# A change to a kernel

A Trainium2 kernel in raw Bass. Each change is traced through the code before it is run; then its result is given, and at the end why.

## The inputs

The reference program's inputs, by name, type and shape:

~~~text
L0_attn_hidden_states: float32 [2, 1024, 1024]
L0_attn_Wqkv: float32 [3072, 1024]
L0_attn_q_ln_w: float32 [1024]
L0_attn_q_ln_b: float32 [1024]
L0_attn_k_ln_w: float32 [1024]
L0_attn_k_ln_b: float32 [1024]
L0_attn_Wout: float32 [1024, 1024]
L0_ffn_weight_real: float32 [1024, 1024]
L0_ffn_bias: float32 [1024]
~~~

## The kernel

This version passes the check below. Parts that the changes do not touch are left out, as marked.

~~~python
from contextlib import ExitStack
import concourse.bass as bass
from concourse import mybir
F32, F16, BF16, U16 = mybir.dt.float32, mybir.dt.float16, mybir.dt.bfloat16, mybir.dt.uint16
ALU = mybir.AluOpType
ACT = mybir.ActivationFunctionType
AX = mybir.AxisListType.X
P = 128
BATCH, SEQ, DM = 2, 1024, 1024
HEADS, DH = 32, 32
TOK = BATCH * SEQ
NT = TOK // P
KT = DM // P
QT = SEQ // P
HALF = 512
LN_EPS = 1e-5
CLIP = 8.0
SX = 256.0
SW = 256.0
GH = 4
NG = HEADS // GH
GROUPS = BATCH * NG
RING = 2
def ready(n, ring=RING):
    return n + 1 + ring
def slot_free(n):
    return n + 1
def stored(j):
    return 16 * j + 16
def tile_loop(eng, step):
    step(0, 0, 0, first=True)
    with eng.Fori(0, NT // 2 - 1) as it:
        step(it * 2 + 1, 1, it)
        step(it * 2 + 2, 0, it + 1)
    step(NT - 1, 1, NT // 2 - 1)
def staggered_loop(eng, step):
    for t in range(2):
        step(t, t, 0, t)
    with eng.Fori(1, NT // 2 - 1) as it:
        for p in range(2):
            step(it * 2 + p, p, it, None)
    for t in range(NT - 2, NT):
        step(t, t % 2, t // 2, t)
def build_program(nc, x, wqkv_t, wout_t, wffn_t, ffn_bias, q_w, q_b, k_w, k_b,
                  ident_h, ident_b, mask_nat, mask_tr, q_fill, k_fill, k_extra, out):
    q_scr = nc.dram_tensor("q_scr", [HEADS, 2 * DH, TOK], F16, kind="Internal").ap()
    k_scr = nc.dram_tensor("k_scr", [HEADS, 2 * DH, TOK], F16, kind="Internal").ap()
    v_scr = nc.dram_tensor("v_scr", [NT, P, HEADS * DH], F32, kind="Internal").ap()
    s_scr = nc.dram_tensor("s_scr", [2 * GROUPS, GH, HALF], F32, kind="Internal").ap()
    r_scr = nc.dram_tensor("r_scr", [2 * GROUPS, GH, HALF], F32, kind="Internal").ap()
    base_scr = nc.dram_tensor("base_scr", [NT, P, DM], F32, kind="Internal").ap()
    ctx = ExitStack()
    with ctx:
        WORDS = 52864
        arena = ctx.enter_context(nc.sbuf_tensor("arena", [P, WORDS], F32))
        small = ctx.enter_context(nc.sbuf_tensor("small", [P, 288], F32))
        def f32(at, n):
            return arena[:, at:at + n]
        def f16(at, n):
            return arena[:, at:at + n // 2].bitcast(F16)
# ... lines 61 to 66 left out
        START = at
# ... lines 68 to 96 left out
        STACKS = 3
# ... lines 98 to 100 left out
        PSLOTS = 4
        PW = GH * HALF
# ... lines 103 to 105 left out
        vg = [f32(at + s * DM, DM).rearrange("p (t j d) -> p t j d", t=QT, j=GH) for s in range(2)]; at += 2 * DM
        os_sb = [f32(at + s * DM, DM).rearrange("p (a q) -> p a q", a=2) for s in range(2)]; at += 2 * DM
        rb = [os_sb[s][:, 1, :] for s in range(2)]
        ot_at = [W1_AT + s * DM for s in range(12)] + [at + s * DM for s in range(2)]
        at += 2 * DM
        assert at <= W0_AT and W1_AT + 12 * DM <= stack_at[0]
        ot_at += [vst_at + s * DM for s in range(2)]
        ot = [f16(a, 2 * SEQ).rearrange("p (s t) -> p s t", s=2) for a in ot_at]
# ... lines 114 to 134 left out
        ps = ctx.enter_context(nc.psum_tensor("ps", [P, 8, HALF], F32))
        def banks(b, n):
            return ps[:, b:b + n, :].rearrange("p b n -> p (b n)")
        def bank16(b):
            return ps[:, b, :].bitcast(F16)
        def sem(name):
            return ctx.enter_context(nc.semaphore(name))
# ... lines 142 to 148 left out
        t_st = [sem(f"t_st{s}") for s in range(2)]
        v_st = [sem(f"v_st{s}") for s in range(2)]
        v_ld = [sem(f"v_ld{s}") for s in range(2)]
        stack_ld = [sem(f"stack_ld{s}") for s in range(STACKS)]
# ... lines 153 to 158 left out
        r_ld = sem("r_ld")
# ... lines 160 to 197 left out
        add_done = sem("add_done")
        pv_done = sem("pv_done")
        o_out = sem("o_out")
        s_out = sem("s_out")
        rec_done = sem("rec_done")
        on_done = sem("on_done")
        oh_done = sem("oh_done")
        ol_done = sem("ol_done")
# ... lines 206 to 210 left out
        F, Q, K, V, WO = range(5)
        LNQ = {Q: "q", K: "k"}
        PIECES = []
        for j in range(GH):
            PIECES += [(j, [(0, 0, P, 0), (1, 0, 2 * P, P)]), (j, [(2, 0, 3 * P, 0)]), (j, [(3, 0, 4 * P, 0)])]
        NA = len(PIECES)
# ... lines 217 to 220 left out
        ROWB, ROWA = 2, NA + 3
        ITEMS = len(PIECES) + 2
        RB = 3
        NATB, TRB, O_BANK, S_BANK = (4, 5, 6), (7, 0, 1), 2, 3
        CHUNKS = [(0, t) for t in range(QT // 2)] + [(1, t) for t in range(QT)]
        NC = len(CHUNKS)
        QB_END = (QT // 2 - 1, NC - 1)
        def span(c):
            qb, t = CHUNKS[c]
            at = max(0, P * t - HALF * qb)
            return qb, t, at, HALF - at
        NATS = [4, 3, 3, 2, 5, 4, 4, 4, 5, 4, 2, 2]
        assert sum(NATS) == ITEMS
        PV_AFTER = {(1, 0): [-2], (2, 0): [-1], (2, 3): [0], (4, 2): [1], (5, 2): [2], (6, 2): [3],
                    (7, 1): [4], (8, 1): [5], (8, 3): [6], (10, 0): [7, 8], (11, 2): [9]}
        def due(c, j):
            return sum(NATS[:c]) + NATS[c] * (j + 1) // GH
        DIRECT = [qb == 0 or t == 0 for qb, t in CHUNKS]
        ADDS = QT - 2
        def adds_for(k):
            n, (qb, t) = k // NC, CHUNKS[k % NC]
            return ADDS * n + (max(1, t - 1) if qb == 1 and t > 0 else 0)
        V_FIRST = NT - 4
        def use(s, pos):
            return ITEMS * s + pos - (1 if s or pos > ROWB else 0)
        def piece_at(pos):
            return PIECES[pos - (pos > ROWB) - (pos > ROWA)]
        def due_in_v(t, k):
            return (ITEMS * ((t - V_FIRST) * (KT - 1) + k + 1)) // ((NT - V_FIRST) * (KT - 1))
        def blk_no(n, qb):
            return 2 * n + qb
        def need(eng, s, v):
            if v > 0:
                eng.wait_ge(s, v)
        SCALE = float(DH) ** -0.5
# ... lines 256 to 268 left out
        def stack_loaded(n):
            return 16 * 7 * (n // STACKS + 1)
        def load_vg(eng, n):
            b, g = n // NG, n % NG
            eng.dma_start(vg[n % 2].rearrange("p t j d -> p t (j d)"),
                          v_scr[b * QT:(b + 1) * QT, :, g * GH * DH:(g + 1) * GH * DH]
                          .rearrange("t p c -> p t c")).then_inc(v_ld[n % 2], 16)
        block = ctx.enter_context(nc.Block())
        @block.sync
        def _(sp):
            def load_x(t, p, j):
                sp.wait_ge(xn_done, slot_free(t))
                sp.dma_start(xc[p], x[bass.ds(t * P, P), :]).then_inc(x_ld[p], 16)
            def load_w(blk, t, p, j):
                sp.wait_ge(w_hi, slot_free(t + NT * (blk - 1)))
                sp.wait_ge(w_lo, slot_free(t + NT * (blk - 1)))
                sp.dma_start(stage[p], w_src[blk][bass.ds(j * P, P), p * HALF:(p + 1) * HALF])\
                  .then_inc(w_ld[p], 16)
            def store_base(t, p):
                sp.wait_ge(mm_out, ready(t))
                sp.dma_start(base_scr[bass.ds(t, 1), :, :].rearrange("o p n -> p (o n)"), fb[p])\
                  .then_inc(base_st[p], 16)
# ... lines 291 to 319 left out
            def store_v(t, p):
                sp.wait_ge(mm_out, ready(t + NT * V))
                sp.dma_start(v_scr[bass.ds(t, 1), :, :].rearrange("o p n -> p (o n)"),
                             vst[p]).then_inc(v_st[p], 16)
            def row_a_in(n):
                sp.wait_ge(nat_out, use(n, ROWA) + 1 + RB)
                sp.dma_start(qs[n % STACKS][P - 1:P, 0], row_a[n % 2][0:16, :]).then_inc(rowa_ld, 16)
            def row_b_in(n):
                sp.wait_ge(nat_out, (use(n + 1, ROWB) if n < GROUPS - 1 else use(GROUPS, 0)) + 1 + RB)
                sp.dma_start(qs[n % STACKS][P - 1:P, 1], row_b[n % 2][0:16, :]).then_inc(rowb_ld, 16)
            def sums_out(m):
                sp.wait_ge(s_out, m + 1)
                sp.dma_start(s_scr[m], os_sb[m % 2][0:P:DH, 1, :]).then_inc(s_st, 16)
                sp.wait_ge(s_st, 16 * (m + 1))
                need(sp, rec_done, m - 1)
                sp.dma_start(rin[m % 2], s_scr[m].rearrange("j (a q) -> (j a) q", q=16)).then_inc(s_ld, 16)
            def recips_in(m):
                sp.wait_ge(rec_done, m + 1)
                sp.dma_start(r_scr[m].rearrange("j (a q) -> (j a) q", q=16), rout[m % 2]).then_inc(r_st, 16)
                sp.wait_ge(r_st, 16 * (m + 1))
                need(sp, on_done, m - 1)
                for j in range(GH):
                    sp.dma_start(rb[m % 2][j * DH:(j + 1) * DH, :], r_scr[m, j].partition_broadcast(DH))\
                      .then_inc(r_ld, 16)
            def load_base(t, p):
                need(sp, c_out, t - 1)
                sp.dma_start(basec[p], base_scr[t]).then_inc(base_ld[p], 16)
                sp.dma_start(xres[p], x[t * P:(t + 1) * P, :]).then_inc(base_ld[p], 16)
            def store_out(t, p):
                sp.wait_ge(c_out, t + 1)
                sp.dma_start(out[t * P:(t + 1) * P, :], outc[p]).then_inc(out_st[p], 16)
            for t in range(2):
                load_w(WO, t, t, 0)
            for s in range(2):
                sp.wait_ge(t_st[s], stored(NT))
            for s in range(STACKS):
                sp.dma_start(qs[s][3 * DH:P].rearrange("p a j t -> p (a j t)"), q_fill).then_inc(fill_ld, 16)
# ... lines 357 to 359 left out
                load_stack(sp, n)
            store_v(0, 0)
            for t in range(2, NT):
                load_w(WO, t, t % 2, t // 2)
                store_v(t - 1, 1 - t % 2)
            row_a_in(0)
            store_v(NT - 1, 1)
            sp.wait_ge(mm_done, NT * 4)
            for n in range(2):
                for s in range(2):
                    sp.wait_ge(v_st[s], stored(QT // 2))
                load_vg(sp, n)
            for n in range(GROUPS):
                row_b_in(n)
                if n > 0:
                    sums_out(blk_no(n - 1, 1))
                    if n == 1:
                        for s in range(2):
                            sp.wait_ge(v_st[s], stored(NT // 2))
                    if n < GROUPS - 1:
                        load_vg(sp, n + 1)
                    if n + 2 < GROUPS:
                        sp.wait_ge(st_done, NC * GH * n)
                        load_stack(sp, n + 2)
                if n < GROUPS - 1:
                    row_a_in(n + 1)
                if n > 0:
                    recips_in(blk_no(n - 1, 1))
                sums_out(blk_no(n, 0))
                recips_in(blk_no(n, 0))
            sp.wait_ge(st_done, NC * GH * (GROUPS - 2))
            for t in range(2):
                load_base(t, t)
            sp.wait_ge(st_done, NC * GH * (GROUPS - 1))
            sp.dma_start(bias, ffn_bias.partition_broadcast(P)).then_inc(bias_ld, 16)
            sums_out(blk_no(GROUPS - 1, 1))
            recips_in(blk_no(GROUPS - 1, 1))
            for t in range(2, NT):
                load_base(t, t % 2)
                store_out(t - 2, t % 2)
            for t in range(NT - 2, NT):
                store_out(t, t % 2)
            for p in range(2):
                sp.wait_ge(out_st[p], 16 * (NT // 2))
        @block.gpsimd
        def _(pool):
            for s in (rstd_done, lo_done):
                pool.sem_inc(s, RING)
            for col, value in ((expo, -0.5), (eps_x, LN_EPS), (eps_qk, LN_EPS * (SX * SW) ** 2),
                               (plus_sx, SX), (minus_sx, -SX)):
                nc.gpsimd.memset(col, value).then_inc(setup, 1)
            pool.wait_ge(setup, 5)
            def variance_plus(g, p, eps):
                pool.wait_ge(stats, ready(g))
                nc.gpsimd.tensor_tensor(var_eps[p], mv[p][:, 1:2], eps, ALU.add).then_inc(ve_done, 1)
                pool.wait_ge(ve_done, g + 1)
            def f_step(t, p):
                variance_plus(t, p, eps_x)
                nc.gpsimd.tensor_tensor(plain[p], var_eps[p], expo, ALU.pow).then_inc(pow_done, 1)
                pool.wait_ge(pow_done, t + 1)
                pool.wait_ge(xn_done, slot_free(t))
                nc.gpsimd.tensor_tensor(minus[p], plain[p], minus_sx, ALU.mult)
                nc.gpsimd.tensor_tensor(rs[p], plain[p], plus_sx, ALU.mult).then_inc(nb_part, 1)
                pool.wait_ge(nb_part, t + 1)
                nc.gpsimd.tensor_tensor(nb[p], mv[p][:, 0:1], minus[p], ALU.mult).then_inc(rstd_done, 1)
            for t in range(2):
                f_step(t, t)
            for j in range(1, KT // 2):
                pool.wait_ge(abs_done, j + 1)
                if j > 1:
                    pool.wait_ge(asump_done, j - 1)
                nc.gpsimd.tensor_tensor(asum[0], wf[0] if j == 1 else asum[0], wf[j], ALU.add)\
                  .then_inc(asump_done, 1)
            with pool.Fori(1, NT // 2) as i:
                for p in range(2):
                    f_step(i * 2 + p, p)
            for blk in (Q, K):
                def qk_step(t, p, j, first=False):
                    g, q = t + NT * blk, t + NT * (blk - 1)
                    variance_plus(g, p, eps_qk)
                    pool.wait_ge(u_done, slot_free(q))
                    nc.gpsimd.tensor_tensor(rs[p], var_eps[p], expo, ALU.pow).then_inc(rstd_done, 1)
                    pool.wait_ge(hi_done, ready(q))
                    nc.gpsimd.tensor_tensor(qhl[p][:, :, 1, :],
                                            u[p].rearrange("p (h d) -> p h d", h=HEADS),
                                            qhl[p][:, :, 0, :], ALU.subtract).then_inc(lo_done, 1)
                tile_loop(pool, qk_step)
            def o_norm(n, qb):
                m = blk_no(n, qb)
                pool.wait_ge(r_ld, 16 * GH * (m + 1))
                o = os_sb[m % 2][:, 0, :]
                nc.gpsimd.tensor_tensor(o, o, rb[m % 2], ALU.mult).then_inc(on_done, 1)
            def o_low(n, qb):
                m = blk_no(n, qb)
                pool.wait_ge(oh_done, m + 1)
                part = [ot[n][:, s, qb * HALF:(qb + 1) * HALF] for s in range(2)]
                nc.gpsimd.tensor_tensor(part[1], os_sb[m % 2][:, 0, :], part[0], ALU.subtract).then_inc(ol_done, 1)
            def add_in(n, c):
                qb, t, at, w = span(c)
                k = n * NC + c
                pool.wait_ge(exp_done, GH * (k + 1))
                if t == 2:
                    need(pool, pv_done, n * NC)
                need(pool, add_done, adds_for(k) - 1)
                former = p32[(k - 1) % PSLOTS] if t == 2 else acc[:, :, at:HALF]
                nc.gpsimd.tensor_tensor(acc[:, :, at:HALF], former, p32[k % PSLOTS][:, :, 0:w], ALU.add)\
                  .then_inc(add_done, 1)
            for n in range(GROUPS):
                for c in range(NC):
                    if not DIRECT[c] and CHUNKS[c][1] > 1:
                        add_in(n, c)
                    if n > 0:
                        if c == 0:
                            o_norm(n - 1, 0)
                        if c == 2:
                            o_low(n - 1, 0)
                        if c == 6:
                            o_norm(n - 1, 1)
                        if c == 9:
                            o_low(n - 1, 1)
            for qb in range(2):
                o_norm(GROUPS - 1, qb)
                o_low(GROUPS - 1, qb)
            pool.wait_ge(bias_ld, 16)
            for t in range(NT):
                p = t % 2
                pool.wait_ge(base_ld[p], 32 * (t // 2 + 1))
                nc.gpsimd.tensor_tensor(basec[p], basec[p], xres[p], ALU.add).then_inc(xres_done, 1)
                pool.wait_ge(xres_done, t + 1)
                nc.gpsimd.tensor_tensor(basec[p], basec[p], bias, ALU.add).then_inc(resid_done, 1)
        @block.scalar
        def _(act):
            for s in (w_hi, xn_done, xh_done, xth_out, hi_done, qt_out):
                act.sem_inc(s, RING)
            for s in (*t_st, *v_st):
                act.sem_inc(s, 16)
            def split_hi(blk, t, p, j):
                act.wait_ge(w_ld[p], j * 16 + (16 * KT * (blk - 1) + 16))
                nc.scalar.activation(wsl[blk % 2][:, bass.ds(j, 1), 0, p * HALF:(p + 1) * HALF]
                                     .rearrange("p o n -> p (o n)"), stage[p], ACT.Copy, scale=SW)\
                  .then_inc(w_hi, 1)
            def xt_high(t, p):
                act.wait_ge(xt_done, ready(t))
                nc.scalar.activation(xnt[:, bass.ds(t, 1), :, 0, :].rearrange("p o k c -> p (o k) c"),
                                     bank16(4 + 2 * p).rearrange("p (k t) -> p k t", k=KT), ACT.Copy)\
                  .then_inc(xth_out, 1)
            def normalize_x(t, p, j):
                act.wait_ge(x_ld[p], j * 16 + 16)
                act.wait_ge(rstd_done, ready(t))
                act.wait_ge(xl_done, slot_free(t))
                nc.scalar.activation(u[p], xc[p], ACT.Identity, bias=nb[p], scale=rs[p])\
                  .then_inc(xn_done, 1)
                act.wait_ge(xn_done, ready(t))
                act.wait_ge(xt_done, slot_free(t))
                nc.scalar.activation(xh[p], u[p], ACT.Copy).then_inc(xh_done, 1)
            for t in range(2):
                normalize_x(t, t, 0)
            for j in range(KT):
                act.wait_ge(wf_ld[j], 16)
                nc.scalar.activation(wsl[F][:, j, 0, :], wf[j], ACT.Sign).then_inc(sign_done, 1)
            xt_high(0, 0)
            act.wait_ge(asump_done, KT // 2 - 1)
            act.wait_ge(asumv_done, KT // 2 - 1)
            for t in range(2):
                split_hi(Q, t, t, 0)
            with act.Fori(1, NT // 2) as j:
                for p in range(2):
                    xt_high(j * 2 + p - 1, 1 - p)
                    split_hi(Q, j * 2 + p, p, j)
                    normalize_x(j * 2 + p, p, j)
            xt_high(NT - 1, 1)
            def turn_out(scr, q, t, p, stores):
                act.wait_ge(qt_done, ready(q))
                act.wait_ge(t_st[p], stored(stores))
                half = HEADS // 4
                for c in range(2):
                    ins = nc.scalar.activation(
                        tbuf[p][:, c * half:(c + 1) * half, :],
                        bank16(4 + 2 * p + c).rearrange("p (j t) -> p j t", t=P), ACT.Copy)
                ins.then_inc(qt_out, 1)
                act.wait_ge(qt_out, ready(q))
                dst = scr.rearrange("h r t -> (h r) t").rearrange("(j p) t -> p j t", p=P)
                act.dma_start(dst[:, :, bass.ds(t * P, P)], tbuf[p]).then_inc(t_st[p], 16)
            for s in range(2):
                act.wait_ge(base_st[s], stored(NT // 2))
            for blk in (Q, K):
                act.wait_ge(mm_done, NT * blk)
                def qk_step(t, p, j, first=False):
                    q = t + NT * (blk - 1)
                    split_hi(blk + 1, t, p, j)
                    if not first:
                        before = (j if p else j - 1) + NT // 2 * (blk - 1)
                        turn_out({Q: q_scr, K: k_scr}[blk], q - 1, t - 1, 1 - p, before)
                    elif blk == K:
                        turn_out(q_scr, NT - 1, NT - 1, 1, NT // 2 - 1)
                    act.wait_ge(u_done, ready(q))
                    act.wait_ge(qt_done, slot_free(q))
                    nc.scalar.activation(qhl[p][:, :, 0, :],
                                         u[p].rearrange("p (h d) -> p h d", h=HEADS),
                                         ACT.Copy).then_inc(hi_done, 1)
                tile_loop(act, qk_step)
            act.wait_ge(mm_done, NT * V)
            for t in range(NT):
                p, j = t % 2, t // 2
                split_hi(WO, t, p, j)
                if t == 0:
                    turn_out(k_scr, 2 * NT - 1, NT - 1, 1, NT - 1)
            def exps(n, c, j):
                k = n * NC + c
                x = GH * k + j
                w = span(c)[3]
                if j == 0:
                    need(act, pv_done, k - PSLOTS + 1)
                    need(act, add_done, adds_for(k - PSLOTS))
                act.wait_ge(st_done, x + 1)
                nc.scalar.activation(p32[k % PSLOTS][:, j, 0:w], ps[:, TRB[x % RB], 0:w],
                                     ACT.Exp, scale=SCALE).then_inc(exp_done, 1)
            def os_copy(n, qb):
                m = blk_no(n, qb)
                act.wait_ge(pv_done, n * NC + QB_END[qb] + 1)
                need(act, ol_done, m - 1)
                nc.scalar.activation(os_sb[m % 2][:, 0, :], ps[:, O_BANK, :], ACT.Copy).then_inc(o_out, 1)
                nc.scalar.activation(os_sb[m % 2][:, 1, :], ps[:, S_BANK, :], ACT.Copy).then_inc(s_out, 1)
            def o_high(n, qb):
                m = blk_no(n, qb)
                act.wait_ge(on_done, m + 1)
                nc.scalar.activation(ot[n][:, 0, qb * HALF:(qb + 1) * HALF], os_sb[m % 2][:, 0, :], ACT.Copy)\
                  .then_inc(oh_done, 1)
            act.wait_ge(mm_done, NT * 4)
            act.wait_ge(w_lo, ready(NT * 4 - 1))
            for s in range(2):
                act.wait_ge(v_st[s], stored(NT // 2))
            for n in range(GROUPS):
                for c in range(NC):
                    for j in range(GH):
                        exps(n, c, j)
                        if n > 0:
                            if (c, j) == (0, 3):
                                o_high(n - 1, 0)
                            if (c, j) == (2, 0):
                                os_copy(n - 1, 1)
                            if (c, j) == (8, 1):
                                o_high(n - 1, 1)
                        if (c, j) == (6, 2):
                            os_copy(n, 0)
            o_high(GROUPS - 1, 0)
            os_copy(GROUPS - 1, 1)
            o_high(GROUPS - 1, 1)
        @block.vector
        def _(dve):
            for s in (w_lo, stats, xl_done, xtl_out, mm_out, u_done):
                dve.sem_inc(s, RING)
            dve.sem_inc(nat_out, RB)
            for s in base_st:
                dve.sem_inc(s, 16)
            nc.vector.memset(ones_w, SW).then_inc(ones_v, 1)
            nc.vector.memset(ones, 1.0).then_inc(ones_set, 1)
            def split_lo(blk, t, p, j):
                dve.wait_ge(w_hi, ready(t + NT * (blk - 1)))
                part = [wsl[blk % 2][:, bass.ds(j, 1), s, p * HALF:(p + 1) * HALF]
                        .rearrange("p o n -> p (o n)") for s in range(2)]
                nc.vector.scalar_tensor_tensor(part[1], stage[p], SW, part[0], ALU.mult, ALU.subtract)\
                  .then_inc(w_lo, 1)
            def statistics(g, p, between):
                for c in range(2):
                    ins = nc.vector.bn_stats(bst[p][:, 6 * c:6 * c + 6], xc[p][:, c * HALF:(c + 1) * HALF])
                ins.then_inc(bn_part, 1)
                dve.wait_ge(bn_part, g + 1)
                dve.wait_ge(rstd_done, slot_free(g))
                between()
                nc.vector.bn_aggr(mv[p], bst[p]).then_inc(stats, 1)
            def f_out(t, p, j):
                dve.wait_ge(mm_done, t + 1)
                dve.wait_ge(base_st[p], stored(j))
                nc.vector.tensor_tensor(fb[p], banks(2 * p, 2), alpha, ALU.mult).then_inc(mm_out, 1)
            def xt_low(t, p):
                dve.wait_ge(xt_done, ready(t))
                nc.vector.tensor_copy(xnt[:, bass.ds(t, 1), :, 1, :].rearrange("p o k c -> p (o k) c"),
                                      bank16(5 + 2 * p).rearrange("p (k t) -> p k t", k=KT))\
                  .then_inc(xtl_out, 1)
            def x_low(t, p):
                dve.wait_ge(xh_done, ready(t))
                nc.vector.tensor_tensor(xl[p], u[p], xh[p], ALU.subtract).then_inc(xl_done, 1)
            def f_step(t, p, j, last=False):
                xt_low(t - 1, 1 - p)
                if last:
                    split_lo(Q, t, p, j)
                else:
                    dve.wait_ge(x_ld[1 - p], (j + p) * 16 + 16)
                    statistics(t + 1, 1 - p, lambda: split_lo(Q, t, p, j))
                x_low(t, p)
                f_out(t - 2, p, j - 1)
            for t in range(2):
                dve.wait_ge(x_ld[t], 16)
                statistics(t, t, lambda: None)
            for t in range(2):
                x_low(t, t)
            xt_low(0, 0)
            for j in range(KT):
                dve.wait_ge(sign_done, j + 1)
                nc.vector.scalar_tensor_tensor(wf[j], wf[j], -1.0, wf[j], ALU.mult, ALU.max)\
                  .then_inc(abs_done, 1)
                if j == KT // 2:
                    dve.wait_ge(x_ld[0], 32)
                    statistics(2, 0, lambda: None)
            for j in range(KT // 2 + 1, KT):
                dve.wait_ge(abs_done, j + 1)
                if j > KT // 2 + 1:
                    dve.wait_ge(asumv_done, j - KT // 2 - 1)
                nc.vector.tensor_tensor(asum[1], wf[KT // 2] if j == KT // 2 + 1 else asum[1], wf[j],
                                        ALU.add).then_inc(asumv_done, 1)
            for t in range(2):
                split_lo(Q, t, t, 0)
            dve.wait_ge(alpha_sum, 1)
            nc.vector.tensor_scalar(alpha, banks(2, 2), 1.0 / (DM * SX), None, ALU.mult)\
              .then_inc(alpha_set, 1)
            dve.wait_ge(alpha_set, 1)
            with dve.Fori(1, NT // 2 - 1) as j:
                for p in range(2):
                    f_step(j * 2 + p, p, j)
            f_step(NT - 2, 0, NT // 2 - 1)
            f_step(NT - 1, 1, NT // 2 - 1, last=True)
            xt_low(NT - 1, 1)
            for p in range(2):
                f_out(NT - 2 + p, p, NT // 2 - 1)
            def clipped(g, p, dst):
                dve.wait_ge(mm_done, g + 1)
                lim = CLIP * SX * SW
                nc.vector.tensor_scalar(dst[p], banks(2 * p, 2), lim, -lim, ALU.min, ALU.max)\
                  .then_inc(mm_out, 1)
            dve.wait_ge(xn_done, ready(NT - 1))
            dve.wait_ge(bc_ld, 16 * 4)
            for blk in (Q, K):
                def qk_step(t, p, j, first=False):
                    g, q = t + NT * blk, t + NT * (blk - 1)
                    w, b = ln_w[LNQ[blk]], ln_b[LNQ[blk]]
                    clipped(g, p, xc)
                    dve.wait_ge(mm_out, ready(g))
                    statistics(g, p, lambda: split_lo(blk + 1, t, p, j))
                    dve.wait_ge(rstd_done, ready(g))
                    dve.wait_ge(lo_done, slot_free(q))
                    nc.vector.scalar_tensor_tensor(u[p], xc[p], mv[p][:, 0:1], w, ALU.subtract, ALU.mult)\
                      .then_inc(uw_done, 1)
                    dve.wait_ge(uw_done, q + 1)
                    nc.vector.scalar_tensor_tensor(u[p], u[p], rs[p], b, ALU.mult, ALU.add)\
                      .then_inc(u_done, 1)
                tile_loop(dve, qk_step)
            def maxima(s, pos):
                j, parts = piece_at(pos)
                dve.wait_ge(nat_done, use(s, pos) + 1)
                for i, key, width, col in parts:
                    at = j * 4 + (i if i < 4 else 16 + i - 4 if key == 0 else 32 + i - 4)
                    ins = nc.vector.tensor_reduce(negm[s % 2][:, at:at + 1],
                                                  ps[:, NATB[use(s, pos) % RB], col:col + width],
                                                  AX, ALU.max, negate=True)
                ins.then_inc(nat_out, 1)
            def both_halves(n):
                dve.wait_ge(nat_out, use(n, ITEMS - 1) + 1 + RB)
                nc.vector.tensor_tensor(negm[n % 2][:, 16:32], negm[n % 2][:, 16:32], negm[n % 2][:, 32:48],
                                        ALU.min).then_inc(negm_done, 1)
            def row_out(n, at, row, loads):
                dve.wait_ge(nat_done, at + 1)
                need(dve, loads, 16 * (n - 1))
                nc.vector.tensor_copy(row[n % 2][0:16, :], bank16(NATB[at % RB])[0:16, 0:P]).then_inc(nat_out, 1)
            def nat_item(s, pos):
                if pos == ROWB:
                    if s > 0:
                        row_out(s - 1, use(s, ROWB), row_b, rowb_ld)
                elif pos == ROWA:
                    row_out(s, use(s, ROWA), row_a, rowa_ld)
                else:
                    maxima(s, pos)
                    if pos == ITEMS - 1:
                        both_halves(s)
            for t in range(NT):
                p, j = t % 2, t // 2
                if t >= V_FIRST:
                    for pos in range(due_in_v(t, -1), due_in_v(t, KT - 2)):
                        nat_item(0, pos)
                dve.wait_ge(v_st[p], stored(j))
                clipped(t + NT * V, p, vst)
                split_lo(WO, t, p, j)
            def recips(n, qb):
                m = blk_no(n, qb)
                dve.wait_ge(s_ld, 16 * (m + 1))
                need(dve, r_st, 16 * (m - 1))
                nc.vector.reciprocal(rout[m % 2], rin[m % 2]).then_inc(rec_done, 1)
            dve.wait_ge(v_st[1], stored(NT // 2))
            for n in range(GROUPS):
                for pos in range(ITEMS):
                    if n < GROUPS - 1:
                        nat_item(n + 1, pos)
                    elif pos == 0:
                        row_out(n, use(GROUPS, 0), row_b, rowb_ld)
                    if pos == 16 and n > 0:
                        recips(n - 1, 1)
                    if pos == 31:
                        recips(n, 0)
            def c_out_step(t, p):
                dve.wait_ge(c_done, t + 1)
                dve.wait_ge(resid_done, t + 1)
                need(dve, out_st[p], 16 * (t // 2))
                nc.vector.scalar_tensor_tensor(outc[p], banks(4 + 2 * p, 2), 1.0 / (SX * SW), basec[p],
                                               ALU.mult, ALU.add).then_inc(c_out, 1)
            recips(GROUPS - 1, 1)
            c_out_step(0, 0)
            for t in range(1, NT):
                c_out_step(t, t % 2)
        @block.tensor
        def _(pe):
            for s in (xt_done, qt_done):
                pe.sem_inc(s, RING)
            pe.wait_ge(const_ld, 16 * 4)
            def turn_x(t, p):
                pe.wait_ge(xl_done, ready(t))
                pe.wait_ge(xth_out, slot_free(t))
                pe.wait_ge(xtl_out, slot_free(t))
                for c, part in enumerate((xh[p], xl[p])):
                    for k in range(KT):
                        ins = nc.tensor.transpose(bank16(4 + 2 * p + c)[:, k * P:(k + 1) * P],
                                                  part[:, k * P:(k + 1) * P], idh)
                ins.then_inc(xt_done, 1)
            def product(dst, lhs, wparts, passes, between=None):
                order = [(a, b) for a in range(2) for b in range(2) if (a, b) in passes]
                for k in range(KT):
                    for a, b in order:
                        for c in range(2):
                            ins = nc.tensor.matmul(dst[c], lhs(k, a),
                                                   wparts[:, k, b, c * HALF:(c + 1) * HALF],
                                                   start=(k == 0 and (a, b) == order[0]),
                                                   stop=(k == KT - 1 and (a, b) == order[-1]))
                    if between and k < KT - 1:
                        between(k)
                return ins
            THREE = ((0, 0), (0, 1), (1, 0))
            TWO = ((0, 0), (1, 0))
            def block_product(blk, t, p, between=None):
                pe.wait_ge(mm_out, slot_free(t + NT * blk))
                product([ps[:, 2 * p + c, :] for c in range(2)],
                        lambda k, a: xnt[:, bass.ds(t, 1), k, a, :].rearrange("p o c -> p (o c)"),
                        wsl[blk % 2], TWO if blk == F else THREE, between).then_inc(mm_done, 1)
            def f_product(t, p):
                pe.wait_ge(xth_out, ready(t))
                pe.wait_ge(xtl_out, ready(t))
                block_product(F, t, p)
            for t in range(2):
                turn_x(t, t)
            pe.wait_ge(sign_done, KT)
            f_product(0, 0)
            pe.wait_ge(ones_set, 1)
            pe.wait_ge(asump_done, KT // 2 - 1)
            pe.wait_ge(asumv_done, KT // 2 - 1)
            for c in range(2):
                for s in range(2):
                    ins = nc.tensor.matmul(ps[:, 2 + c, :], ones, asum[s][:, c * HALF:(c + 1) * HALF],
                                           start=(s == 0), stop=(s == 1))
            ins.then_inc(alpha_sum, 1)
            turn_x(2, 0)
            pe.wait_ge(alpha_set, 1)
            f_product(1, 1)
            with pe.Fori(1, NT // 2 - 1) as j:
                for p in range(2):
                    turn_x(j * 2 + p + 1, 1 - p)
                    f_product(j * 2 + p, p)
            turn_x(NT - 1, 1)
            f_product(NT - 2, 0)
            f_product(NT - 1, 1)
            def turn_qk(q, p):
                pe.wait_ge(lo_done, ready(q))
                pe.wait_ge(qt_out, slot_free(q))
                for m in range(HEADS // 2):
                    src = qhl[p][:, 2 * m:2 * m + 2, :, :].rearrange("p h s d -> p (h s d)")
                    ins = nc.tensor.transpose(bank16(4 + 2 * p + m // 8)[:, (m % 8) * P:(m % 8 + 1) * P],
                                              src, idh)
                ins.then_inc(qt_done, 1)
            for blk in (Q, K):
                pe.wait_ge(w_lo, ready(NT * blk - 1))
                def step(t, p, j, first=False):
                    block_product(blk, t, p)
                    if blk == K or not first:
                        turn_qk(t + (NT * (blk - 1) - 1), 1 - p)
                tile_loop(pe, step)
            def maxima(s, pos):
                j, parts = piece_at(pos)
                q, k = qs[s % STACKS], ks[s % STACKS]
                pe.wait_ge(nat_out, use(s, pos) + 1)
                for i, key, width, col in parts:
                    dst = ps[:, NATB[use(s, pos) % RB], col:col + width]
                    diagonal = key + width == P * (i + 1)
                    ins = nc.tensor.matmul(dst, q[0:P - 1, i // 4, j, i % 4 * P:(i % 4 + 1) * P], k[0:P - 1, j, key:key + width],
                                           start=True, stop=not diagonal)
                    if diagonal:
                        ins = nc.tensor.matmul(dst[:, width - P:width], idb, mnat, start=False, stop=True)
                ins.then_inc(nat_done, 1)
            def row(src, at):
                pe.wait_ge(nat_out, at + 1)
                nc.tensor.transpose(bank16(NATB[at % RB])[0:16, 0:P], src, idh).then_inc(nat_done, 1)
            def row_a_turn(n):
                pe.wait_ge(nat_out, use(n, NA) + 1 + RB)
                row(negm[n % 2][:, 0:16], use(n, ROWA))
            def row_b_turn(n, at):
                pe.wait_ge(negm_done, n + 1)
                row(negm[n % 2][:, 16:32], at)
            def nat_item(s, pos):
                if pos == ROWB:
                    if s > 0:
                        row_b_turn(s - 1, use(s, ROWB))
                elif pos == ROWA:
                    row_a_turn(s)
                else:
                    if pos == 0:
                        pe.wait_ge(stack_ld[s % STACKS], stack_loaded(s))
                    maxima(s, pos)
# ... lines 873 to 884 left out
                def between(k):
                    for pos in range(due_in_v(t, k - 1), due_in_v(t, k)):
                        nat_item(0, pos)
                block_product(V, t, t % 2, between)
            def scores(n, c, j):
                x = (n * NC + c) * GH + j
                qb, t, at, w = span(c)
                q, k = qs[n % STACKS], ks[n % STACKS]
                q0 = qb * HALF + at
                need(pe, exp_done, x - RB + 1)
                dst = ps[:, TRB[x % RB], 0:w]
                diagonal = q0 == P * t
                ins = nc.tensor.matmul(dst, k[:, j, t * P:(t + 1) * P], q[:, qb, j, at:at + w],
# ... lines 898 to 901 left out
            def with_v(k):
                n, c = k // NC, k % NC
                qb, t, at, w = span(c)
                first, last = t == 0, c == QB_END[qb]
                p, v = p32[k % PSLOTS], vg[n % 2]
                pe.wait_ge(exp_done, GH * (k + 1))
                if first:
                    need(pe, o_out, blk_no(n, qb))
                if c == 0:
                    pe.wait_ge(v_ld[n % 2], 16 * (n // 2 + 1))
                def dst(bank, j, at):
                    return ps[j * DH:(j + 1) * DH, bank, at:HALF]
                for j in range(GH):
                    ins = nc.tensor.matmul(dst(O_BANK, j, at), v[:, t, j, :], p[:, j, 0:w], start=first, stop=last)
                if first:
                    need(pe, s_out, blk_no(n, qb))
                if DIRECT[c]:
                    for j in range(GH):
                        ins = nc.tensor.matmul(dst(S_BANK, j, at), ones_w, p[:, j, 0:w],
                                               start=first, stop=last and qb == 0)
                if last and qb == 1:
                    pe.wait_ge(add_done, ADDS * (n + 1))
                    for j in range(GH):
                        ins = nc.tensor.matmul(dst(S_BANK, j, 0), ones_w, acc[:, j, :], start=False, stop=True)
                ins.then_inc(pv_done, 1)
            pe.wait_ge(mm_out, ready(NT * 4 - 1))
            pe.wait_ge(ones_v, 1)
            for n in range(GROUPS):
                pe.wait_ge(rowa_ld, 16 * (n + 1))
                for c in range(NC):
                    if c == QB_END[0] + 1:
                        pe.wait_ge(rowb_ld, 16 * (n + 1))
                    for j in range(GH):
                        scores(n, c, j)
                        if n < GROUPS - 1:
                            for pos in range(due(c, j - 1), due(c, j)):
                                nat_item(n + 1, pos)
                        elif (c, j) == (0, 0):
                            row_b_turn(n, use(GROUPS, 0))
                        for late in PV_AFTER.get((c, j), []):
                            if n > 0 or late >= 0:
                                with_v(n * NC + late)
            def out_product(t):
                need(pe, c_out, t - 1)
                i, b = t % QT, t // QT
                if i == 0:
                    pe.wait_ge(ol_done, 2 * NG * (b + 1))
                product([ps[:, 4 + 2 * (t % 2) + c, :] for c in range(2)],
                        lambda k, a: ot[b * NG + k][:, a, i * P:(i + 1) * P],
                        wo, THREE).then_inc(c_done, 1)
            pe.wait_ge(nat_out, use(GROUPS, 0) + 1 + RB)
            out_product(0)
            for k in range(GROUPS * NC - 2, GROUPS * NC):
                with_v(k)
            pe.wait_ge(exp_done, GROUPS * NC * GH)
            for t in range(1, NT):
                out_product(t)
_INS = ["L0_attn_hidden_states", "L0_attn_Wqkv", "L0_attn_Wout", "L0_ffn_weight_real", "L0_ffn_bias",
# ... lines 960 to 975 left out
    def bf(v):
        return (v.astype(np.float32).view(np.uint32) >> 16).astype(np.uint16)
    return {"ident_h": eye.astype(np.float16), "ident_b": bf(eye), "mask_nat": bf(nat),
            "mask_tr": bf(nat.T.copy()), "q_fill": q_fill, "k_fill": k_fill, "k_extra": k_extra}
def kernel(**inputs):
# ... lines 981 to 996 left out
    args = [nc.dram_tensor(f"in_{n}", v.shape, mybir.dt.from_np(v.dtype), kind="ExternalInput").ap()
            for n, v in arrays.items()]
    out = nc.dram_tensor("out_dram", (TOK, DM), F32, kind="ExternalOutput").ap()
# ... lines 1000 to 1003 left out
~~~

## The check

Each version is built for the chip and then run in the instruction-level simulator with its race detector on. The run must end, and the outputs must be finite and agree with the reference within bounds. A version can fail by a data race, a semaphore race, a deadlock, NaN or inf, wrong values, a read of memory that it has not written, or a refusal by the build. The simulator fills memory that was never written with NaN and refuses most reads of bytes that still belong to an earlier tile.

## Change 1, to the kernel above

~~~diff
--- before.py
+++ after.py
@@ -447,11 +447,15 @@
             def o_norm(n, qb):
                 m = blk_no(n, qb)
                 pool.wait_ge(r_ld, 16 * GH * (m + 1))
+                pool.wait_ge(o_out, m + 1)
                 o = os_sb[m % 2][:, 0, :]
                 nc.gpsimd.tensor_tensor(o, o, rb[m % 2], ALU.mult).then_inc(on_done, 1)
             def o_low(n, qb):
                 m = blk_no(n, qb)
                 pool.wait_ge(oh_done, m + 1)
+                if (n, qb) == (0, 0):
+                    for s in range(2):
+                        pool.wait_ge(v_st[s], stored(NT // 2))
                 part = [ot[n][:, s, qb * HALF:(qb + 1) * HALF] for s in range(2)]
                 nc.gpsimd.tensor_tensor(part[1], os_sb[m % 2][:, 0, :], part[0], ALU.subtract).then_inc(ol_done, 1)
             def add_in(n, c):
@@ -574,21 +578,21 @@
                 act.wait_ge(st_done, x + 1)
                 nc.scalar.activation(p32[k % PSLOTS][:, j, 0:w], ps[:, TRB[x % RB], 0:w],
                                      ACT.Exp, scale=SCALE).then_inc(exp_done, 1)
-            def os_copy(n, qb):
+            def o_copy(n, qb):
                 m = blk_no(n, qb)
                 act.wait_ge(pv_done, n * NC + QB_END[qb] + 1)
                 need(act, ol_done, m - 1)
                 nc.scalar.activation(os_sb[m % 2][:, 0, :], ps[:, O_BANK, :], ACT.Copy).then_inc(o_out, 1)
-                nc.scalar.activation(os_sb[m % 2][:, 1, :], ps[:, S_BANK, :], ACT.Copy).then_inc(s_out, 1)
             def o_high(n, qb):
                 m = blk_no(n, qb)
                 act.wait_ge(on_done, m + 1)
+                if (n, qb) == (0, 0):
+                    for s in range(2):
+                        act.wait_ge(v_st[s], stored(NT // 2))
                 nc.scalar.activation(ot[n][:, 0, qb * HALF:(qb + 1) * HALF], os_sb[m % 2][:, 0, :], ACT.Copy)\
                   .then_inc(oh_done, 1)
             act.wait_ge(mm_done, NT * 4)
             act.wait_ge(w_lo, ready(NT * 4 - 1))
-            for s in range(2):
-                act.wait_ge(v_st[s], stored(NT // 2))
             for n in range(GROUPS):
                 for c in range(NC):
                     for j in range(GH):
@@ -597,13 +601,13 @@
                             if (c, j) == (0, 3):
                                 o_high(n - 1, 0)
                             if (c, j) == (2, 0):
-                                os_copy(n - 1, 1)
+                                o_copy(n - 1, 1)
                             if (c, j) == (8, 1):
                                 o_high(n - 1, 1)
                         if (c, j) == (6, 2):
-                            os_copy(n, 0)
+                            o_copy(n, 0)
             o_high(GROUPS - 1, 0)
-            os_copy(GROUPS - 1, 1)
+            o_copy(GROUPS - 1, 1)
             o_high(GROUPS - 1, 1)
         @block.vector
         def _(dve):
@@ -744,13 +748,21 @@
                 dve.wait_ge(s_ld, 16 * (m + 1))
                 need(dve, r_st, 16 * (m - 1))
                 nc.vector.reciprocal(rout[m % 2], rin[m % 2]).then_inc(rec_done, 1)
-            dve.wait_ge(v_st[1], stored(NT // 2))
+            def s_copy(n, qb):
+                m = blk_no(n, qb)
+                dve.wait_ge(pv_done, n * NC + QB_END[qb] + 1)
+                need(dve, on_done, m - 1)
+                nc.vector.tensor_copy(os_sb[m % 2][:, 1, :], ps[:, S_BANK, :]).then_inc(s_out, 1)
             for n in range(GROUPS):
                 for pos in range(ITEMS):
                     if n < GROUPS - 1:
                         nat_item(n + 1, pos)
                     elif pos == 0:
                         row_out(n, use(GROUPS, 0), row_b, rowb_ld)
+                    if pos == due(2, 0) and n > 0:
+                        s_copy(n - 1, 1)
+                    if pos == due(6, 2):
+                        s_copy(n, 0)
                     if pos == 16 and n > 0:
                         recips(n - 1, 1)
                     if pos == 31:
@@ -761,6 +773,7 @@
                 need(dve, out_st[p], 16 * (t // 2))
                 nc.vector.scalar_tensor_tensor(outc[p], banks(4 + 2 * p, 2), 1.0 / (SX * SW), basec[p],
                                                ALU.mult, ALU.add).then_inc(c_out, 1)
+            s_copy(GROUPS - 1, 1)
             recips(GROUPS - 1, 1)
             c_out_step(0, 0)
             for t in range(1, NT):
~~~

### Trace

1. The hunks in order, without judgement.
 - Pool `o_norm`: adds a wait `o_out >= m + 1`. Pool `o_low(0, 0)`: adds waits on both `v_st` at `stored(8)`.
 - Scalar: `os_copy` becomes `o_copy` and loses the copy of `S_BANK` (bank 3) with its `s_out` increment.
 - Scalar: the two `v_st` waits move from before the group loop to `o_high(0, 0)`.
 - Vector: the wait on `v_st[1]` before the group loop goes. `s_copy` appears (reads bank 3, writes `os_sb[m % 2][:, 1, :]`, increments `s_out`) at `pos == due(2, 0)`, at `pos == due(6, 2)` and once after the loop.

2. `o_norm` multiplies `os_sb[m%2][:,0,:]` by `rb[m%2]`, which is `os_sb[m%2][:,1,:]`. Formerly `r_ld` came by way of `s_out`, which the scalar queue raised after `o_out`. Now `s_out` comes from the vector engine, so `r_ld` no longer proves the O copy by way of `s_out`. `pool.wait_ge(o_out, m + 1)` supplies exactly block m: for m=0 value 1, for m=31 value 32. `o_high` and `o_low` follow through `on_done` and `oh_done`.

3. Is bank 3 ordered on both sides of `s_copy`? It waits for `pv_done >= n*NC + QB_END[qb] + 1`. NC is 4+8=12 and `QB_END` is (3, 11). Block (0,0) waits for 4, block (0,1) for 12, block (15,1) for 192. The increment sits on the last matmul of `with_v`, and matmuls complete in program order by the TensorE page of the Trainium skill, so all writes of both banks have landed. The next write of bank 3 is at the next `first` chunk, after `need(pe, s_out, blk_no(n, qb))`: block m needs `s_out >= m`, hence copy m-1.

4. Can two engines meet in one bank? The scalar engine reads bank 2 while the vector engine reads bank 3. After `o_out` the PE may write bank 2 while bank 3 is still being read. The PSUM page of the Trainium skill makes collisions a matter of bank and quadrant, and these banks differ. The score banks are 7, 0, 1, the nat banks 4, 5, 6, and `out_product` uses 4 to 7. None is bank 2 or 3.

5. `s_copy(m)` overwrites the row half of slot m%2. Earlier users are block m-2: its `s_scr` store, its four `rb` loads, and the pool read. `need(dve, on_done, m - 1)` means norms 0 to m-2 are complete; norm m-2 waited for `r_ld`, which follows `r_st`, `rec_done`, `s_ld`, and `s_st`. For m=2 the wait is 1, for m=31 it is 30. `o_high` and `o_low` read only half 0, so dropping `ol_done` from this copy loses nothing. `o_copy` keeps `ol_done >= m - 1` for half 0.

6. Progress at the first placement. `due(2,0)` = 7 + 3//4 = 7. The vector queue handles nat item 7, then waits for `pv_done >= 12n`. The PE reaches `with_v(12n-1)` at (2,0) after issuing items 0 to 6, and issues item 7 at (2,1), since `due(2,1)` = 8. Must the PE have `s_out` before item 7? The next `first` chunk, `with_v(12n)`, is at (2,3). Item 7 needs nat items up to 4 evacuated; items 8 and 9, at (2,2) and (2,3), need up to 6. All of these precede the copy, so neither side blocks.

7. Progress at the second placement. `due(6,2)` = 21 + 4*3//4 = 24. The PE issues item 23 and then `with_v(12n+3)` at (6,2), and item 24 at (6,3). `with_v(12n+4)`, the one that needs `s_out >= 2n+1`, is at (7,1). Item 24 needs only items through 21, item 26 at (7,1) needs through 23. The vector queue can therefore reach its copy and the PE reaches item 24 without it.

8. Could the `on_done` waits close a cycle through the pool? `s_copy(n-1,1)` needs 2n-2 norms, the last one `o_norm(n-2,1)` at c=6 of group n-1. It needs `recips(n-2,1)`, done at vector pos 16 of group n-1, earlier in the vector queue. `s_copy(n,0)` needs 2n-1 norms, the last `o_norm(n-1,0)` at c=0 of group n; `recips(n-1,0)` was at pos 31 of group n-1. Both reciprocals precede the waiting copies. The new pool wait for `o_norm(n-1,1)` at c=6 needs `o_copy(n-1,1)`, placed at scalar (2,0), which itself needs `o_low(n-2,1)` from pool c=9 of group n-1. That chain also only goes backwards.

9. The sync queue. In iteration n it does `row_b_in(n)`, which needs nat item 2, then `sums_out(2n-1)`, satisfied at vector pos 7, then `row_a_in(n+1)` (item 15), `recips_in(2n-1)` (pos 16), `sums_out(2n)` (pos 24), `recips_in(2n)` (pos 31). The vector order 7, 16, 24, 31 agrees. The PE needs `rowb_ld` at c=4 before item 12 onward, and that load is first in the iteration. No wait points forward.

10. Last group and tail. For n=15 there are no nat items; pos 0 is `row_out`, then copies at 7 and 24. After the loop `s_copy(15,1)` waits for 192. The PE does `out_product(0)` first, which needs `ol_done >= 16`, long met, and then `with_v(190)` and `with_v(191)`. `add_done >= 96` comes from pool adds of c=11 in group 15, before its tail norms. `recips(15,1)` follows the copy, then `c_out_step(0)`. The scalar tail `o_high(15,0)` needs `recips(15,0)` at pos 31, ahead of the vector tail. It ends.

11. What did the removed `v_st` waits protect? The stores read `vst`. `ot_at` ends with `vst_at + s * DM`, so ot[14] and ot[15] cover those words. The first write of ot[14] comes far after `o_high(0,0)`, where the scalar engine now waits for 144 on both semaphores; the pool does so in `o_low(0,0)`. The value 144 is 16 plus eight stores of 16, the final value, so only the full set meets it.

12. Does anything earlier touch `vst`? Now `exps` may write `p32` before the last V store lands. The placement of `p32`, `negm`, `row_b`, `rin`, `rout` is in left-out lines. Yet `p32`, `acc`, `row_b` and `os_sb` are all still live when ot[14] and ot[15] are written in groups 14 and 15, in the passing code. An overlap with `vst` would have corrupted those results, so they lie elsewhere.

13. Did the removed waits also order `tbuf` stores? The sync queue waits `t_st[s] >= stored(NT)` before the fills, stack loads and `store_v(0,0)`. `exps` waits for `st_done`, the PE starts scores after `rowa_ld`, and that DMA is issued after the `t_st` waits. The vector engine already passed `v_st[p] >= stored(7)` in its V loop, which implies the same. For `os_sb`, `pv_done` reaches back through `exp_done` to the scalar waits on `mm_done` 64 and `w_lo`. `ot[0]` over the V weights is still behind `mm_done >= NT * 4`.

14. Legality: `nc.vector.tensor_copy` from fp32 PSUM to fp32 SBUF, [128, 512], one PSUM input. Waits on DMA semaphores by the pool and scalar queues are ordinary. On the vector queue the copy is followed by nat reductions or `recips`; `recips` reads `rin`, which arrives through `s_ld`, after `s_out`. No same-engine read follows the copy unguarded.

15. Weighing. No fault was found. The riskiest new access is the vector write of `os_sb[m % 2][:, 1, :]` over a former `rb`, closed by `need(dve, on_done, m - 1)`. The pool's lost order with the O copy is closed by `pool.wait_ge(o_out, m + 1)`. What remains is an unseen overlay that relied on the removed `v_st` waits. The forecast is a pass.

Verdict before the run: it passes the check (chance of passing: 88 in 100).

### Result

The version passed the check. It also gave the right result on a Trainium2 chip.

## Why change 1 passed

A near version failed with a data race:

~~~text
RaceCondition: Single-core race (core 0)
READ(arena) without proper synchronization with prior op WRITE(arena) which is Activation instruction #1079, but this READ is only synchronized with Activation instructions through #1078.
Prior Instruction I-4133 : ACT Activation wait:S[ol_done]>=30 out=[dt.float32@arena_set+13696:[[52864, 128], [1, 512]]] in=[dt.float32@ps_set+1024:[[4096, 128], [1, 512]], 0, 1, 0] func=ActivationFunctionType.Copy  update:S[o_out]++1
[cut]
~~~

From that version to this one:

~~~diff
--- before.py
+++ after.py
@@ -448,4 +448,5 @@
                 m = blk_no(n, qb)
                 pool.wait_ge(r_ld, 16 * GH * (m + 1))
+                pool.wait_ge(o_out, m + 1)
                 o = os_sb[m % 2][:, 0, :]
                 nc.gpsimd.tensor_tensor(o, o, rb[m % 2], ALU.mult).then_inc(on_done, 1)
@@ -453,4 +454,7 @@
                 m = blk_no(n, qb)
                 pool.wait_ge(oh_done, m + 1)
+                if (n, qb) == (0, 0):
+                    for s in range(2):
+                        pool.wait_ge(v_st[s], stored(NT // 2))
                 part = [ot[n][:, s, qb * HALF:(qb + 1) * HALF] for s in range(2)]
                 nc.gpsimd.tensor_tensor(part[1], os_sb[m % 2][:, 0, :], part[0], ALU.subtract).then_inc(ol_done, 1)
@@ -583,10 +587,11 @@
                 m = blk_no(n, qb)
                 act.wait_ge(on_done, m + 1)
+                if (n, qb) == (0, 0):
+                    for s in range(2):
+                        act.wait_ge(v_st[s], stored(NT // 2))
                 nc.scalar.activation(ot[n][:, 0, qb * HALF:(qb + 1) * HALF], os_sb[m % 2][:, 0, :], ACT.Copy)\
                   .then_inc(oh_done, 1)
             act.wait_ge(mm_done, NT * 4)
             act.wait_ge(w_lo, ready(NT * 4 - 1))
-            for s in range(2):
-                act.wait_ge(v_st[s], stored(NT // 2))
             for n in range(GROUPS):
                 for c in range(NC):
@@ -749,5 +754,4 @@
                 need(dve, on_done, m - 1)
                 nc.vector.tensor_copy(os_sb[m % 2][:, 1, :], ps[:, S_BANK, :]).then_inc(s_out, 1)
-            dve.wait_ge(v_st[1], stored(NT // 2))
             for n in range(GROUPS):
                 for pos in range(ITEMS):
~~~

The change splits one scalar copy between two engines. Pool's `o_norm` reads both halves of `os_sb[m % 2]`, but its `r_ld` wait now descends from the vector engine's `s_out`. That says nothing about the scalar engine's `o_copy`. The added `pool.wait_ge(o_out, m + 1)` restores the order.

The near version lacks that wait. Its message names I-4133, an Activation with `wait:S[ol_done]>=30` that reads `ps_set+1024` (bank 2, since 2 * 512 = 1024) and updates `o_out`. Since `need(act, ol_done, m - 1)` gives m = 31, this is `o_copy(15, 1)`. The reader is likely Pool's `o_norm(15, 1)`; the message is cut before naming it.

The earlier blocks were covered indirectly. `o_norm(n - 1, 1)` at c = 6 follows an `add_in` whose `exp_done` wait lies past the scalar copy at (2, 0). `o_norm(n, 0)` follows the c = 11 add, past the copy at (6, 2). Only the tail's last block has no later exponential. Before the change, `s_out` followed `o_out` on the scalar queue.

The rule, from code and message: a consumer of two producers on different engines needs, for each, a wait that covers it, directly or indirectly, as through a later compute instruction of that producer's queue or through another engine that waited for it.

The trace in hindsight. The forecast was right. Step 2 decided it by testing `r_ld` against the O copy, though it did not find that only m = 31 was exposed. Step 15 ranked the `on_done` wait as riskier; the near run failed on the order that it put second.

Step 12 is false: "when ot[14] and ot[15] are written in groups 14 and 15". `o_high(n - 1, ...)` writes ot[14] in group 15, and ot[15] is written after the loop. When ot[15] is written `row_b` is no longer live, since the PE waited for its last load, `rowb_ld`, at c = 4 of group 15. Its placement of the buffers rests on left-out lines and on inference, as does the placement of `ot[0]` in step 13. The pass settles, for the check, the doubt in step 15 about an overlay that needed the removed `v_st` waits. The chip run gave the right result.

To carry over. When one of two copies moves to another engine, check every consumer whose only wait descends from the moved copy's semaphore, and check the last block after the loop separately, where no later wait covers it by accident.
